# A change to a kernel

A Trainium2 kernel in raw Bass. Each change is traced through the code before it is run; then its result is given, and at the end why.

## The inputs

From the reference program:

~~~python
kernel_name = 'mk_decoder_postln_d1_seqx_r4_20afd6'
~~~

The reference program's inputs, by name, type and shape:

~~~text
x: float32 [2, 512, 256]
ctx_1024: float32 [2, 1024, 256]
mask_Bx1xSxS2_bk1: bool [2, 1, 512, 1024]
L0_attn_gamma: float32 [256]
L0_attn_beta: float32 [256]
L0_attn_Wqkv: float32 [256, 768]
L0_attn_Wout: float32 [256, 256]
L0_xattn_Wq: float32 [256, 256]
L0_xattn_bq: float32 [256]
L0_xattn_Wk: float32 [256, 256]
L0_xattn_bk: float32 [256]
L0_xattn_Wv: float32 [256, 256]
L0_xattn_bv: float32 [256]
L0_xattn_Wp: float32 [256, 256]
L0_xattn_bp: float32 [256]
L0_ffn_router_w: float32 [8, 256]
L0_ffn_w1: float32 [256, 3072]
L0_ffn_w2: float32 [3072, 256]
~~~

## The kernel

This version passes the check below. Parts that the changes do not touch are left out, as marked.

~~~python
from contextlib import ExitStack
import numpy as np
import concourse.bass as bass
from concourse import mybir
ALU = mybir.AluOpType
ACT = mybir.ActivationFunctionType
AX = mybir.AxisListType
F32 = mybir.dt.float32
F32R = mybir.dt.float32r
BF16 = mybir.dt.bfloat16
I32 = mybir.dt.int32
U8 = mybir.dt.uint8
U16 = mybir.dt.uint16
U32 = mybir.dt.uint32
P = 128
B, S, D = 2, 512, 256
S2 = 1024
H, HD = 16, 16
NT = S // P
# ... lines 20 to 23 left out
E_ = 8
WIDTHS = [256] * 4 + [512] * 4
LEAD = 9
END_LEAD = 6
FINISH_PARTS = 6
UNITS = [(e, k) for e in range(E_) for k in range(WIDTHS[e] // P)]
NU = len(UNITS)
LAST = {e: WIDTHS[e] // P - 1 for e in range(E_)}
TASKS = [(u, 0) for u in range(LEAD)]
while len(TASKS) < B * NU:
    _ahead, _behind = (sum(b == c for _, b in TASKS) for c in range(B))
    if _ahead < NU and (_ahead - _behind < END_LEAD or TASKS[-1][1] == TASKS[-2][1] == 1 or
                        (_ahead - _behind == END_LEAD and TASKS[-1][1] == 1)):
        TASKS.append((_ahead, 0))
    else:
        TASKS.append((_behind, 1))
SCALE = float(HD) ** -0.5
# ... lines 41 to 58 left out
OUT_TILES = [OUT_PAIRS[n:n + 3] for n in range(0, len(OUT_PAIRS), 3)]
# ... lines 60 to 99 left out
bias 0, keys 0 0, keys 0 1, qstack 1, keys 1 0, splits 5, keys 1 1, bias 1, qstack 2, qstack 3"""
# ... lines 101 to 110 left out
def expert_stages():
    out, finish = [("in", 0)], []
    for n, (u, b) in enumerate(TASKS):
        out += [("in", n + 1)] if n + 1 < len(TASKS) else []
        out += [("out", n)] + finish[0:1]
        finish = finish[1:]
        e, k = UNITS[u]
        if k == LAST[e] and e < E_ - 1:
            out.append(("add", e, b))
        if u == NU - 1:
            finish = finish + [("finish", b, part) for part in range(FINISH_PARTS)]
    return out + finish
def schedule(kts, engine):
# ... lines 124 to 133 left out
    if len(kts) > 2:
# ... lines 135 to 137 left out
        for j in range(2 * B):
# ... lines 139 to 144 left out
            plan += [("bias", 0), ("bias", 1)] if j == 0 else []
# ... lines 146 to 157 left out
def row_tiles(part=None):
    return range(NT) if part is None else range(NT)[2 * part:2 * part + 2]
def ring_plan(kts):
    def fills(stage, at):
# ... lines 162 to 166 left out
        elif stage in ("sum", "q"):
# ... lines 168 to 172 left out
        elif stage in ("attended", "project"):
            for i in row_tiles(*at[1:]):
# ... lines 175 to 215 left out
        bank = n % NR if n < first_h else (n - first_h) % 4
# ... lines 217 to 223 left out
    for engine, signals in (("act", ("act_emptied",)), ("dve", ("dve_emptied", "ox_split", "xt_split", "ctx_split"))):
# ... lines 225 to 234 left out
def decoder_layer(nc, x, ctx, mask, gamma, beta, Wqkv, Wout, Wq, bq, Wk, bk, Wv, bv, Wp, bp,
                  router_w, w1, w2, out):
    with ExitStack() as stack:
# ... lines 238 to 261 left out
        m["qt"], m["mq"] = qt, mq
        for s in "HL":
            m["wq" + s] = sb("wq" + s, [P, NC, D], F32R)
            m["wkv" + s] = sb("wkv" + s, [P, NC, 2, 2, P], F32R)
            m["wp" + s] = sb("wp" + s, [P, NC, D], F32R)
            m["we" + s] = sb("we" + s, [P, 5, 2 * D], F32R)
        m["raw"] = sb("raw", [P, NRAW, 2 * D])
        m["xr"] = sb("xr", [P, B * NT, D])
        m["xtf"] = sb("xtf", [P, B, NC, S])
        m["xtH"] = sb("xtH", [P, B, NC, S], F32R)
        m["xtL"] = sb("xtL", [P, B, NC, S], F32R)
        m["kt"] = sb("kt", [P, NPR, S2], F32R)
        m["vx"] = sb("vx", [P, S2 // P, HH, 32])
        m["mk"] = sb("mk", [P, 2, HH, STK], F32R)
        m["mu"] = sb("mu", [P, 2, S2], U8)
        m["half"] = sb("half", [P, B], BF16)
        m["shut"] = sb("shut", [P, 2, B, 2])
        m["odd"] = sb("odd", [P, 2 * B])
        m["share"] = sb("share", [P, 4096])
        m["pr"] = sb("pr", [P, NP // 2, S])
        m["oxH"] = sb("oxH", [P, NC, S], F32R)
        m["oxL"] = sb("oxL", [P, NC, S], F32R)
        m["mterm"] = sb("mterm", [P, 2048])
        m["tmp"] = sb("tmp", [P, 4, S])
        m["kf"] = sb("kf", [P, 2, P])
        m["qf"] = sb("qf", [P, 2, NT, P])
        m["cx"] = sb("cx", [P, 2, 2, D])
        m["cH"] = sb("cH", [P, NC, 2 * P], F32R)
        m["cL"] = sb("cL", [P, NC, 2 * P], F32R)
        m["st"] = sb("st", [P, NT, 6])
        m["mv"] = sb("mv", [P, NT, 2])
        m["rv"] = sb("rv", [P, 3, NT])
        m["mx"] = sb("mx", [P, NT, HH, 2])
        m["re"] = sb("re", [P, B * NT, E_])
        m["flag"] = sb("flag", [1, 1], I32)
        m["least"] = sb("least", [P, 2])
        m["top"] = sb("top", [P, B * NT, E_])
        m["idx"] = sb("idx", [P, B * NT, E_], U32)
        m["idxf"] = sb("idxf", [P, B * NT, E_])
        m["wsum"] = sb("wsum", [P, B * NT, 1])
        m["hot"] = sb("hot", [P, NT, E_])
        m["rd"] = sb("rd", [P, 2, H])
        m["rl"] = sb("rl", [P, NT, H])
        m["comb"] = sb("comb", [P, B * NT, E_])
        banks = [stack.enter_context(nc.psum_tensor(f"bank{i}", [P, 512], F32)) for i in range(8)]
        sems = {}
        for name in ("consts", "small", "w_split", "filled", "act_emptied", "dve_emptied",
# ... lines 309 to 315 stand in the diff
        for name, n in (("x_loaded", B * NT), ("w_loaded", NRAW), ("mu_loaded", 2), ("cx_loaded", 2)):
            sems[name] = [sem(f"{name}{i}") for i in range(n)]
        io = dict(x=x, ctx=ctx, mask=mask, gamma=gamma, beta=beta, Wqkv=Wqkv, Wout=Wout, Wq=Wq, bq=bq,
                  Wk=Wk, bk=bk, Wv=Wv, bv=bv, Wp=Wp, bp=bp, router_w=router_w, w1=w1, w2=w2, out=out)
        emit(nc, io, m, banks, sems)
def emit(nc, io, m, banks, s):
    kts = K = KG = NS = SN = tiles = readers = before_y = None
    def attend_to(key_tiles):
        nonlocal kts, K, KG, NS, SN, tiles, readers, before_y
        kts = key_tiles
        K = len(kts)
        KG = K // 2
        NS = -(-K // 4)
        SN = min(K, 4) * P
        tiles, readers, before_y = ring_plan(kts)
    attend_to(ALL_KEYS)
    def either(eng, rest, *counters):
        eng.wait_ge(s["flag_ready"], 1)
        flag = eng.value_load(m["flag"][0:1, 0:1], min_val=0, max_val=1)
        start = [c[0] for c in counters]
        with eng.If(flag == 1):
            attend_to(LAST_KEYS)
            rest()
        for c, v in zip(counters, start):
            c[0] = v
        with eng.Else():
            attend_to(ALL_KEYS)
            rest()
    def bank(*key):
        return banks[tiles[key][0]]
    def filled(eng, *key):
        eng.wait_ge(s["filled"], tiles[key][1])
    def emptied(eng, *key):
        who, count = readers[key]
        eng.wait_ge(s[who], count)
    pieces = ["wqkv0", "wqkv1", "wqkv2", "wout", "wkv0", "wkv1", "wq", "wp"]
    EARLY_PIECES = 3
    PIECE = {name: n + 1 for n, name in enumerate(pieces)}
    NSM = len(pieces)
    raw_jobs = pieces + [("unit", u) for u in range(NU)]
    def raw_slot(n):
        slot = n % NRAW
        return slot, 16 * sum(1 + (isinstance(job, tuple) or job.startswith("wkv"))
                              for job in raw_jobs[slot:n + 1:NRAW])
    def piece(part, name):
        if name.startswith("wqkv"):
            q = int(name[4])
# ... lines 363 to 398 left out
    def key_cols(j, k0, n=P):
        first = (j * K * P if K == 2 else 0) + k0 * P
        return slice(first, first + n)
# ... lines 402 to 412 left out
    def expert_weights(part, u):
# ... lines 414 to 422 left out
        n = 2 * (slot - 9) + "HL".index(part)
# ... lines 424 to 435 left out
    with block:
        @block.sync
        def _(sp):
            def load_raw(n):
# ... lines 440 to 442 left out
                if n >= NRAW:
                    sp.wait_ge(s["w_split"], n - NRAW + 1)
                dst = m["raw"][:, slot, :]
                if isinstance(job, tuple):
                    u = job[1]
                    sp.dma_start(dst[:, 0:D].rearrange("p (c n) -> p c n", c=NC),
                                 io["w1"][:, u * P:(u + 1) * P].rearrange("(c p) n -> p c n", p=P)).then_inc(done, 16)
                    sp.dma_start(dst[:, D:2 * D], io["w2"][u * P:(u + 1) * P, :]).then_inc(done, 16)
                elif job.startswith("wqkv"):
                    q = int(job[4])
                    sp.dma_start(dst.rearrange("p (c n) -> p c n", c=NC),
                                 io["Wqkv"][:, q * D:(q + 1) * D].rearrange("(c p) n -> p c n", p=P)).then_inc(done, 16)
                elif job in ("wout", "wq", "wp"):
                    w = {"wout": io["Wout"], "wq": io["Wq"], "wp": io["Wp"]}[job]
                    sp.dma_start(dst.rearrange("p (c n) -> p c n", c=NC),
                                 w.rearrange("(c p) n -> p c n", p=P)).then_inc(done, 16)
                else:
                    c = int(job[3])
                    for a, w in enumerate((io["Wk"], io["Wv"])):
                        sp.dma_start(dst.rearrange("p (f a n) -> p f a n", f=2, a=2)[:, :, a, :],
                                     w[c * P:(c + 1) * P, :].rearrange("p (f n) -> p f n", f=2)).then_inc(done, 16)
            for t in range(NT):
                sp.dma_start(m["xr"][:, t, :], io["x"][0, t * P:(t + 1) * P, :]).then_inc(s["x_loaded"][t], 16)
            for n in range(2):
                load_raw(n)
            with nc.allow_non_contiguous_dma("256 elements each, once"):
                for name in ("gamma", "beta"):
                    sp.dma_start(m[name[:3]][:, :], io[name].rearrange("(c p) -> p c", p=P)).then_inc(s["small"], 16)
            load_raw(2)
            for t in range(NT, B * NT):
                sp.dma_start(m["xr"][:, t, :],
                             io["x"][1, (t - NT) * P:(t - NT + 1) * P, :]).then_inc(s["x_loaded"][t], 16)
            sp.dma_start(MALL, io["mask"].rearrange("b o (p r) k -> (b o p) r k", r=MROWS)
                         ).then_inc(s["mask_loaded"], 16)
            for n in range(3, NRAW):
                load_raw(n)
            for b in range(B):
                sp.dma_start(m["cx"][:, b, :, :], io["ctx"][b, SKIPPED:S2, :].rearrange("(k p) d -> p k d", p=P)
                             ).then_inc(s["cx_loaded"][b], 16)
            for name in ("bq", "bk", "bv", "bp"):
                sp.dma_start(m[name][:, :], io[name].rearrange("(a d) -> a d", a=1).broadcast_to([P, D])
                             ).then_inc(s["biases"], 16)
            for n in range(NRAW, NSM):
                load_raw(n)
            with nc.allow_non_contiguous_dma("2048 elements, once"):
                for c in range(NC):
                    sp.dma_start(m["rw"][:, c, :], io["router_w"][:, c * P:(c + 1) * P].rearrange("e p -> p e")
                                 ).then_inc(s["rw_loaded"], 16)
            def load_ctx(n):
                q, g = n // KG, n % KG
                if n < 2:
                    filled(sp, "cT", "early")
                    sp.wait_ge(s["cx_loaded"][n], 16)
                else:
                    filled(sp, "cT", (n - 2) // KG, (n - 2) % KG)
                k0 = kts[2 * g]
                sp.dma_start(m["cx"][:, n % 2, :, :],
                             io["ctx"][passes(kts, q)[0] // 2, k0 * P:(k0 + 2) * P, :].rearrange(
                                 "(k p) d -> p k d", p=P)).then_inc(s["cx_loaded"][n % 2], 16)
            def load_mask(n):
                b, i = n // NT, n % NT
                if n >= 2:
                    sp.wait_ge(s["mb_ready"], n - 1)
                sp.dma_start(m["mu"][:, n % 2, 0:K * P],
                             io["mask"][b, 0, i * P:(i + 1) * P, kts[0] * P:(kts[-1] + 1) * P]
                             ).then_inc(s["mu_loaded"][n % 2], 16)
            def rest():
                for b in range(B):
                    for i in range(NT if K > 2 else 0):
                        load_mask(NT * b + i)
                    for n in range(2 * KG if K > 2 else 0):
# ... lines 514 to 524 stand in the diff
            pool.memset(m["ident"][:, :], 0.0).then_inc(s["pool_step"], 1)
            pool.memset(m["blocks"][:, :], 1.0).then_inc(s["pool_step"], 1)
            pool.wait_ge(s["pool_step"], 2)
            pool.affine_select(out=m["ident"][:, :], in_=m["ident"][:, :], compare_op=ALU.not_equal, fill=1.0,
                               base=0, pattern=[[-1, P]], channel_multiplier=1).then_inc(s["pool_step"], 1)
            v = m["blocks"][:, :].rearrange("p (a e) -> p a e", e=HD)
            pool.affine_select(out=v, in_=v, compare_op=ALU.is_ge, fill=0.0, base=0,
                               pattern=[[-HD, P // HD], [0, HD]], channel_multiplier=1).then_inc(s["pool_step"], 1)
            pool.wait_ge(s["pool_step"], 4)
            v = m["blocks"][:, :].rearrange("p (a e) -> p a e", e=HD)
            pool.affine_select(out=v, in_=v, compare_op=ALU.is_ge, fill=0.0, base=HD - 1,
                               pattern=[[HD, P // HD], [0, HD]], channel_multiplier=-1).then_inc(s["consts"], 1)
            pool.tensor_copy(m["identb"][:, :], m["ident"][:, :]).then_inc(s["consts"], 1)
            pool.tensor_copy(m["identr"][:, :], m["ident"][:, :]).then_inc(s["consts"], 1)
            pool.iota(m["iota8"][:, :], pattern=[[1, E_]], base=0, channel_multiplier=0,
                      allow_small_or_imprecise_dtypes=True).then_inc(s["consts"], 1)
            pool.memset(m["vx"][:, :, :, HD:32], 0.0).then_inc(s["pool_step"], 1)
            pool.wait_ge(s["pool_step"], 5)
            pool.memset(m["vx"][:, :, :, HD:HD + 1], 1.0).then_inc(s["consts"], 1)
            pool.memset(m["half"][:, :], 0.0).then_inc(s["pool_step"], 1)
            for b in range(B):
                pool.wait_ge(s["pool_step"], 6 + b)
                pool.memset(m["half"][b * P // B:(b + 1) * P // B, b:b + 1], 1.0).then_inc(s["pool_step"], 1)
            pool.wait_ge(s["pool_step"], 6 + B)
            pool.wait_ge(s["xn_ready"], B * NT)
            pool.wait_ge(s["mask_loaded"], 16)
            pool.tensor_copy(MLAST, MALL[:, :, SKIPPED:S2]).then_inc(s["mask_cast"], 1)
            for n, name in enumerate(pieces):
                if n < EARLY_PIECES:
                    continue
                if n == EARLY_PIECES + 1:
                    pool.wait_ge(s["xt_split"], B * NC)
                pool.wait_ge(s["w_high"], n + 1)
                src = m["raw"][:, raw_slot(n)[0], :].rearrange("p (c n) -> p c n", c=2)
                pool.tensor_tensor(piece("L", name), src, piece("H", name).bitcast(F32),
                                   ALU.subtract).then_inc(s["w_split"], 1)
            steps = [6 + B]
            def chain(ins):
                steps[0] += 1
                ins.then_inc(s["pool_step"], 1)
                pool.wait_ge(s["pool_step"], steps[0])
            def split_unit(u):
                slot, count = raw_slot(NSM + u)
                pool.wait_ge(s["w_loaded"][slot], count)
                if u >= NW:
                    pool.wait_ge(s["y_step"], 2 * (TASKS.index((u - NW, 1)) + 1))
                else:
# ... lines 572 to 576 left out
            def mask_terms(n):
# ... lines 578 to 583 left out
                pool.tensor_scalar(mask_term(b, i), m["mu"][:, n % 2, 0:K * P], MASKED, None,
                                   ALU.mult).then_inc(s["mb_ready"], 1)
# ... lines 586 to 616 left out
            def x1_bias(b):
                pool.wait_ge(s["biases"], 64)
                filled(pool, "x1T", b, NC - 1)
                for t in range(NT * b, NT * (b + 1)):
                    pool.tensor_tensor(m["xr"][:, t, :], m["xr"][:, t, :], m["bp"][:, :],
                                       ALU.add).then_inc(s["x1_biased"], 1)
            def rest():
                stacked = 0
                for stage, *at in schedule(kts, "pool"):
# ... lines 626 to 634 left out
                    elif stage == "bias":
# ... lines 636 to 643 left out
        def _(act):
            steps = [0]
            def step(ins):
                ins.then_inc(s["act_step"], 1)
                steps[0] += 1
                return steps[0]
            def evacuate(name, b):
                for c in range(NC):
                    filled(act, name, b, c)
                    pt = bank(name, b, c)[:, :]
                    if name == "xnT":
                        for part in "Hf"[1 - b:]:
                            ins = act.activation(xt(part, b, c), pt, ACT.Identity, bias=m["bet"][:, c:c + 1],
                                                 scale=m["gam"][:, c:c + 1])
# ... lines 658 to 668 left out
            def linear_kv(b, i):
# ... lines 670 to 675 left out
                ins = act.activation(KA[:, i, :], pt[:, 0:D], ACT.Relu, scale=-1.0)
                wait = step(ins)
                act.activation(V1[:, i, :, 0:P], pt[:, D:2 * D].rearrange("p (c v) -> p c v", c=NC), ACT.Copy)
                act.wait_ge(s["act_step"], wait)
                act.activation(KA[:, i, :], KA[:, i, :], ACT.Exp, scale=-1.0).then_inc(s["k_exp"], 1)
# ... lines 681 to 687 left out
            def linear_q(b):
                for c in range(NC):
# ... lines 690 to 692 left out
                    act.wait_ge(s["act_step"], step(
                        act.activation(QA[:, c, :], bank("aq", b, c)[:, :], ACT.Relu, scale=-1.0)))
                    act.activation(QA[:, c, :], QA[:, c, :], ACT.Exp, scale=-1.0).then_inc(s["q_exp"], 1)
# ... lines 696 to 716 left out
            def rest():
# ... lines 718 to 725 left out
                        filled(act, "kT", j, k)
                        act.activation(m["kt"][:, :, key_cols(j, k)],
                                       bank("kT", j, k)[:, :].rearrange("p (r k) -> p r k", r=NPR),
                                       ACT.Copy).then_inc(s["act_emptied"], 1)
                def mask_transposed(b):
                    for k in range(KG):
                        filled(act, "mT", b, k)
                        for a in range(2):
                            ins = act.activation(mask_term_t(b, 2 * k + a),
                                                 bank("mT", b, k)[:, :].bitcast(BF16)[:, a * S:(a + 1) * S],
                                                 ACT.Copy, scale=EASED)
                        ins.then_inc(s["act_emptied"], 1)
                def query_stacks(name, j, i):
                    filled(act, name, j, i)
                    act.activation(m["qt"][qslot(j)][:, :, i * P:(i + 1) * P],
                                   bank(name, j, i)[:, :].rearrange("p (r k) -> p r k", r=NPR),
                                   ACT.Copy).then_inc(s["act_emptied"], 1)
                def probs(j, g, k):
                    for h in range(4):
                        filled(act, "st", j, g, k, h)
                        u = units[0]
                        if u >= NP:
                            act.wait_ge(s["pv_done"], u - NP + 1)
                        elif u == NP // 2:
                            filled(act, "num", B - 1, len(OUT_TILES) - 1)
                        act.activation(probs_at[u % NP], bank("st", j, g, k, h)[:, :], ACT.Exp,
                                       scale=SCALE).then_inc(s["act_emptied"], 1)
                        units[0] += 1
                def norm(j, g):
                    n = gathered[0]
                    act.wait_ge(s["pv_done"], 4 * K * (n + 1))
                    if n >= 2:
                        filled(act, "oN", (n - 2) // 2, (n - 2) % 2)
                    act.activation(RAW[:, n % 2, :], banks[6 + g][:, :], ACT.Copy).then_inc(s["pv_emptied"], 1)
                    gathered[0] += 1
                def round_hidden(n):
                    filled(act, "h", n)
                    if n >= 2:
                        act.wait_ge(s["h_split"], n - 1)
                    act.activation(HID[:, n % 2, :], bank("h", n)[:, :], ACT.Relu).then_inc(s["act_emptied"], 1)
                    emptied(act, "h", n)
                    if n >= 2:
                        act.wait_ge(s["y_step"], 2 * (n - 1))
                    else:
                        filled(act, "st", 2 if K == 2 else 2 * B - 1, 1, K - 1, 3)
                    act.activation(HHI[:, n % 2, :], HID[:, n % 2, :], ACT.Square).then_inc(s["h_high"], 1)
                def route(b):
# ... lines 773 to 779 stand in the diff
                        linear_q(*at)
                    elif stage == "turn":
                        evacuate(*at)
                    elif stage == "round":
                        round_piece(*at)
                    elif stage == "mask":
                        mask_transposed(*at)
                    elif stage == "context":
                        context_of(*at)
                    elif stage == "kturn":
                        key_stacks(*at)
                    elif stage == "qturn":
                        query_stacks("qT", *at)
                    elif stage == "qturn2":
                        query_stacks("qT2", *at)
                    elif stage == "probs":
                        probs(*at)
                    elif stage == "norm":
                        norm(*at)
                    elif stage == "route":
                        route(*at)
                    elif stage == "in":
                        round_hidden(*at)
            either(act, rest, steps)
        @block.vector
        def _(dve):
            steps = [0]
            turns = [0]
            def chain(ins):
                steps[0] += 1
                ins.then_inc(s["dve_step"], 1)
                dve.wait_ge(s["dve_step"], steps[0])
            def statistics(b, rows=None, tiles=range(NT)):
                counts = []
                for n in range(len(tiles) + 1):
                    if n < len(tiles):
                        counts.append(rows(tiles[n]) if rows else (s["x_loaded"][NT * b + tiles[n]], 16))
                    if n:
                        dve.wait_ge(*counts[n - 1])
                        i = tiles[n - 1]
                        ins = dve.bn_stats(m["st"][:, i, :], m["xr"][:, NT * b + i, :])
                chain(ins)
                if tiles[-1] == NT - 1:
                    for i in range(NT):
                        ins = dve.bn_aggr(m["mv"][:, i, :], m["st"][:, i, :])
                    chain(ins)
            def normalise_rows(src, dst, b, ready):
                roots()
                apply_roots(src, dst, b, ready)
            def roots(first=True, last=True):
                v, y, a = m["rv"][:, 0, :], m["rv"][:, 1, :], m["rv"][:, 2, :]
                if first:
                    chain(dve.tensor_scalar(v, m["mv"][:, :, 1], LN_EPS, None, ALU.add))
                    chain(dve.tensor_scalar(y.bitcast(I32), v.bitcast(I32), -0.5, ROOT_SEED, ALU.mult, ALU.add))
                    chain(dve.scalar_tensor_tensor(out=a, in0=y, scalar=ROOT_SQUARE, in1=y, op0=ALU.mult, op1=ALU.mult))
                    chain(dve.tensor_tensor(a, a, v, ALU.mult))
                if last:
                    chain(dve.scalar_tensor_tensor(out=a, in0=a, scalar=ROOT_LINE, in1=a, op0=ALU.add, op1=ALU.mult))
                    chain(dve.scalar_tensor_tensor(out=y, in0=a, scalar=ROOT_CONST, in1=y, op0=ALU.add, op1=ALU.mult))
                    chain(dve.scalar_tensor_tensor(out=a, in0=y, scalar=-0.5, in1=y, op0=ALU.mult, op1=ALU.mult))
                    chain(dve.tensor_tensor(a, a, v, ALU.mult))
                    chain(dve.scalar_tensor_tensor(out=y, in0=a, scalar=1.5, in1=y, op0=ALU.add, op1=ALU.mult))
            def apply_roots(src, dst, b, ready, tiles=range(NT)):
                for i in tiles:
                    t = NT * b + i
                    dve.tensor_scalar(dst[:, t, :], src[:, t, :], m["mv"][:, i, 0:1], m["rv"][:, 1, i:i + 1],
                                      ALU.subtract, ALU.mult).then_inc(ready, 1)
# ... lines 847 to 867 left out
            def linear_sums(b):
                if b:
                    filled(dve, "num", 0, len(OUT_TILES) - 1)
                for c in range(NC):
                    filled(dve, "sum", b, c)
                    pt = bank("sum", b, c)
                    dve.tensor_tensor(KVS[:, c, 0:P], pt[:, 0:P], m["blocks"][:, :], ALU.mult)
                    dve.tensor_scalar(KVS[:, c, P:P + HH],
                                      m["blocks"][:, :].rearrange("p (h e) -> p h e", e=HD)[:, :, 0],
                                      pt[:, P:P + 1], None, ALU.mult).then_inc(s["dve_emptied"], 1)
# ... lines 878 to 883 left out
            def linear_out(b, part=None):
# ... lines 885 to 887 left out
                for g in range(len(OUT_TILES)) if part is None else [part]:
                    filled(dve, "num", b, g)
                    first, n = 3 * g, len(OUT_TILES[g])
                    pt = bank("num", b, g)[:, 0:n * OUT_COLS].rearrange("p (a v) -> p a v", v=OUT_COLS)
                    r = rl[:, first:first + n, :]
                    chain(dve.tensor_scalar(r, pt[:, :, P:OUT_COLS], DEN_EPS, None, ALU.add))
                    chain(dve.reciprocal(r, r))
                    dve.tensor_tensor(OT[:, first:first + n, :].rearrange("p a (h e) -> p a h e", e=HD),
                                      pt[:, :, 0:P].rearrange("p a (h e) -> p a h e", e=HD),
                                      r.unsqueeze(3).broadcast_to([P, n, HH, HD]),
                                      ALU.mult).then_inc(s["dve_emptied"], 1)
# ... lines 899 to 902 left out
            def enter(b):
                statistics(b)
                normalise_rows(m["xr"], XN, b, s["xn_ready"])
# ... lines 906 to 917 left out
            def key_mask():
# ... lines 919 to 922 left out
                for n, share_ in enumerate((-1.0, 0.5)):
                    dve.tensor_scalar(m["shut"][:, :, :, n], counts.rearrange("p (k b) -> p k b", b=B),
                                      share_ * SHUT / S, None, ALU.mult)
                chain(dve.tensor_scalar(m["odd"][:, :], counts, -float(S), None, ALU.add))
                chain(dve.tensor_tensor(m["odd"][:, :], m["odd"][:, :], counts, ALU.mult))
# ... lines 928 to 940 left out
            def attended(b, part=None):
                def rows(i):
                    t = NT * b + i
                    filled(dve, "ao", b, i)
                    dve.scalar_tensor_tensor(out=m["xr"][:, t, :], in0=m["xr"][:, t, :], scalar=2.0,
                                             in1=bank("ao", b, i)[:, 0:D], op0=ALU.mult, op1=ALU.add
                                             ).then_inc(s["dve_emptied"], 1)
                    return s["dve_emptied"], readers["ao", b, i][1]
                if part is None or part < 2:
                    statistics(b, rows, row_tiles(part))
                if part is None or part == 2:
                    roots()
                if part is None or part == 3:
                    apply_roots(m["xr"], m["xr"], b, s["x1_ready"])
# ... lines 955 to 975 left out
            def rest():
# ... lines 977 to 1015 left out
                def maxima(j, i):
                    if K > 2:
                        dve.wait_ge(s["mb_ready"], NT * (j // 2 + 1))
                    for n in range(HH * K // 4):
                        filled(dve, "smax", j, i, n)
                        if K == 2:
                            first = score_parts(n)[0][0]
                            dve.tensor_reduce(m["mx"][:, i, first:first + 3:2, 0],
# ... lines 1024 to 1037 left out
                    chain(dve.tensor_scalar(mq[:, :, MAX_ROW], mx, -1.0, None, ALU.mult))
                    dve.scalar_tensor_tensor(out=mq[:, :, MAX_ROW + 1], in0=mx, scalar=-1.0,
                                             in1=mq[:, :, MAX_ROW].bitcast(F32), op0=ALU.mult,
                                             op1=ALU.subtract).then_inc(s["max_ready"], 1)
                def norm(j, g):
# ... lines 1043 to 1049 left out
                    dve.tensor_tensor(ON[:, :, q * 4 * HD:(q + 1) * 4 * HD].rearrange("p i (h e) -> p i h e", e=HD),
                                      pt[:, :, :, 0:HD], rd.unsqueeze(3).broadcast_to([P, NT, 4, HD]),
                                      ALU.mult).then_inc(s["dve_emptied"], 1)
                def project(b, part=None):
                    def rows(i):
                        t = NT * b + i
                        filled(dve, "p", b, i)
                        dve.wait_ge(s["x1_biased"], t + 1)
                        dve.tensor_tensor(m["xr"][:, t, :], m["xr"][:, t, :], bank("p", b, i)[:, 0:D],
                                          ALU.add).then_inc(s["dve_emptied"], 1)
                        return s["dve_emptied"], readers["p", b, i][1]
                    statistics(b, rows, row_tiles(part))
                def settle(b, part=None):
                    if part is None or part == 0:
                        roots()
                    if part is None or part == 1:
                        apply_roots(m["xr"], m["xr"], b, s["x2_ready"])
                def shares(b, part=None):
                    rows = slice(NT * b, NT * (b + 1))
                    emptied(dve, "route", b)
                    re, top, idxf, wsum, comb = (m[x][:, rows, :] for x in ("re", "top", "idxf", "wsum", "comb"))
                    if part in (None, 0):
                        chain(dve.tensor_scalar(re, re, 1.0, None, ALU.add))
                        chain(dve.reciprocal(re, re))
                        for t in range(NT * b, NT * (b + 1)):
                            ins = dve.max(m["top"][:, t, :], m["re"][:, t, :])
                        chain(ins)
                    if part in (None, 1):
                        for t in range(NT * b, NT * (b + 1)):
                            ins = dve.max_index(m["idx"][:, t, :], m["top"][:, t, :], m["re"][:, t, :])
                        chain(ins)
                        chain(dve.tensor_copy(idxf, m["idx"][:, rows, :]))
                    if part in (None, 2):
                        chain(dve.tensor_tensor(wsum, top[:, :, 0:1], top[:, :, 1:2], ALU.add))
                        chain(dve.tensor_scalar(wsum, wsum, 1e-20, None, ALU.add))
                        chain(dve.reciprocal(wsum, wsum))
                        chain(dve.tensor_tensor(top[:, :, 0:2], top[:, :, 0:2], wsum.broadcast_to([P, NT, 2]), ALU.mult))
                    hot = m["hot"][:, :, :]
                    for k, dst in ((0, hot), (1, comb)):
                        if part in (None, 3 + k):
                            places = m["iota8"][:, :].unsqueeze(1).broadcast_to([P, NT, E_])
                            chain(dve.tensor_tensor(dst, places, idxf[:, :, k:k + 1].broadcast_to([P, NT, E_]),
                                                    ALU.is_equal))
                            chain(dve.tensor_tensor(dst, dst, top[:, :, k:k + 1].broadcast_to([P, NT, E_]), ALU.mult))
                    if part in (None, 4):
                        chain(dve.tensor_tensor(comb, comb, hot, ALU.add))
                def hidden_low(n):
                    emptied(dve, "h", n)
                    chain(dve.tensor_tensor(HLOW[:, n % 2, :], HID[:, n % 2, :], HID[:, n % 2, :], ALU.mult))
                    dve.wait_ge(s["h_high"], n + 1)
                    if n >= 2:
                        dve.wait_ge(s["y_step"], 2 * (n - 1))
                    dve.tensor_tensor(HLO[:, n % 2, :], HLOW[:, n % 2, :], HHI[:, n % 2, :].bitcast(F32),
# ... lines 1103 to 1109 stand in the diff
                    y_read[e, t] = gathers[0]
                    dve.scalar_tensor_tensor(out=m["xr"][:, t, :],
                                             in0=banks[4 + t // 2][:, (t % 2) * D:(t % 2 + 1) * D],
                                             scalar=m["comb"][:, t, e:e + 1], in1=m["xr"][:, t, :],
                                             op0=ALU.mult, op1=ALU.add).then_inc(s["y_emptied"], 1)
                    return s["y_emptied"], gathers[0]
                def gather(e, b):
                    for i in range(NT):
                        gather_rows(e, b, i)
                def finish(b, part):
                    if part < 2:
# ... lines 1121 to 1128 stand in the diff
                        linear_kv(*at)
                    elif stage == "sum":
                        linear_sums(*at)
                    elif stage == "q":
                        linear_q(*at)
                    elif stage == "linear":
                        linear_out(*at)
                    elif stage == "turn":
                        split_rows(*at)
                    elif stage == "attended":
                        attended(*at)
                    elif stage == "csplit":
                        context(KG * at[0] + at[1] + (K > 2), "cT", *at)
                    elif stage == "keys":
                        keys(*at)
                    elif stage == "query":
                        query(*at)
                    elif stage == "qstack":
                        query_stack(*at)
                    elif stage == "maxima":
                        maxima(*at)
                    elif stage == "norm":
                        norm(*at)
                    elif stage == "project":
                        project(*at)
                    elif stage == "settle":
                        settle(*at)
                    elif stage == "shares":
                        shares(*at)
                    elif stage == "in":
                        hidden_low(*at)
                    elif stage == "add":
                        gather(*at)
                    elif stage == "finish":
                        finish(*at)
            either(dve, rest, steps, turns)
        @block.tensor
        def _(pe):
            order = [0]
            def claim(*key):
                bk, n, before = tiles[key]
                order[0] += 1
                assert n == order[0], key
                if before is not None:
                    emptied(pe, *before)
                return banks[bk]
# ... lines 1175 to 1179 left out
            def transposed(name, b):
                src, ready, count = {"xnT": (XN, "xn_ready", NT * (b + 1)),
                                     "aoT": (ON, None, 0), "x1T": (m["xr"], "x1_ready", NT * (b + 1)),
                                     "oxT": (ON, None, 0), "x2T": (m["xr"], "x2_ready", NT * (b + 1))}[name]
# ... lines 1184 to 1290 left out
            def rest():
# ... lines 1292 to 1374 left out
                    pe.wait_ge(s["pv_emptied"], n + 1)
                    pt = claim("oN", j, g)
                    for i in range(NT):
                        ins = pe.transpose(pt[:, i * P:(i + 1) * P], RAW[:, n % 2, i * P:(i + 1) * P],
                                           m["ident"][:, :])
                    ins.then_inc(s["filled"], 1)
                def project(b):
                    pe.wait_ge(s["w_split"], PIECE["wp"])
                    emptied(pe, "oxT", b, NC - 1)
                    for i in range(NT):
                        pt = claim("p", b, i)
                        three(pt[:, 0:D], [(lambda p, c=c: m["ox" + p][:, c, i * P:(i + 1) * P],
                                            lambda p, c=c: m["wp" + p][:, c, :]) for c in range(NC)]
                              ).then_inc(s["filled"], 1)
                def route(b):
                    pe.wait_ge(s["rw_loaded"], 32)
                    pe.wait_ge(s["x2_copied"], NC * (b + 1))
                    pt = claim("route", b)
                    for i in range(NT):
                        for c in range(NC):
                            ins = pe.matmul(pt[:, i * E_:(i + 1) * E_], m["xtf"][:, b, c, i * P:(i + 1) * P],
                                            m["rw"][:, c, :], start=(c == 0), stop=(c == NC - 1))
                    ins.then_inc(s["filled"], 1)
                def expert_in(n):
                    u, b = TASKS[n]
                    pe.wait_ge(s["w_split"], NSM + u + 1)
                    emptied(pe, "x2T", b, NC - 1)
                    pt = claim("h", n)
                    three(pt[:, :], [(lambda p, c=c: expert_weights(p, u)[:, c * P:(c + 1) * P],
                                      lambda p, c=c: xt(p, b, c)) for c in range(NC)]).then_inc(s["filled"], 1)
                def expert_out(n):
                    u, b = TASKS[n]
                    e, k = UNITS[u]
                    pe.wait_ge(s["h_split"], n + 1)
                    if u == 0:
                        if b == 0:
                            for kk in (4, 5):
                                emptied(pe, *before_y[kk])
                        else:
                            pe.wait_ge(s["pv_emptied"], 8)
                    for i in range(NT):
                        t = NT * b + i
                        y = banks[4 + t // 2][:, (t % 2) * D:(t % 2 + 1) * D]
                        if k == 0 and e:
                            pe.wait_ge(s["y_emptied"], y_read[e - 1, b] + 2 * (i // 2) + 2)
                        for p, (x_, y_) in enumerate((("H", "H"), ("H", "L"), ("L", "H"))):
                            ins = pe.matmul(y, {"H": HHI, "L": HLO}[x_][:, n % 2, i * P:(i + 1) * P],
# ... lines 1422 to 1428 stand in the diff
                    if x[0] == "add":
                        y_read[x[1:]] = emptied_rows
                        emptied_rows += NT
                    elif x[0] == "finish":
                        emptied_rows += 2 if x[2] < 2 else 0
                for stage, *at in schedule(kts, "pe")[len(FIRST):]:
                    if stage == "kv":
                        linear_kv(*at)
                    elif stage == "sum":
                        linear_sums(*at)
                    elif stage == "q":
                        linear_q(*at)
                    elif stage == "linear":
                        linear_out(*at)
                    elif stage == "turn":
                        transposed(*at)
                    elif stage == "attended":
                        attended(*at)
                    elif stage == "mask":
                        mask_transposed(*at)
                    elif stage == "context":
                        n = KG * at[0] + at[1]
                        turn_context(n % 2, n // 2 + 1 + (K > 2), "cT", *at)
                    elif stage == "keys":
                        keys(*at)
                    elif stage == "kturn":
                        turn_keys(*at)
                    elif stage == "query":
                        query(*at)
                    elif stage == "qturn":
                        turn_queries(*at)
                    elif stage == "maxima":
                        maxima(*at)
                    elif stage == "qturn2":
                        turn_queries_again(*at)
                    elif stage == "probs":
                        probs(*at)
                    elif stage == "values":
                        values(*at)
                    elif stage == "norm":
                        norm(*at)
                    elif stage == "project":
                        project(*at)
                    elif stage == "route":
                        route(*at)
                    elif stage == "in":
                        expert_in(*at)
# ... lines 1476 to 1494 left out
~~~

## The check

Each version is built for the chip and then run in the instruction-level simulator with its race detector on. The run must end, and the outputs must be finite and agree with the reference within bounds. A version can fail by a data race, a semaphore race, a deadlock, NaN or inf, wrong values, a read of memory that it has not written, or a refusal by the build. The simulator fills memory that was never written with NaN and refuses most reads of bytes that still belong to an earlier tile. The race detector takes semaphore waits and drains, with what follows from them, as order. Queue order serves between TensorE's matmuls and transposes, except in the row-tile case below; on another engine it does not order a compute instruction's write after an earlier compute instruction's read, whatever the distance. It also counts as data races, when nothing orders them, two engines on one PSUM bank and 32-partition quadrant, reads included; two matmuls from different row tiles of one tiling mode into one bank and quadrant; and two Pool instructions in which different Q7 cores both read or both write the same 16 partitions, the cores being counted from each operand's start partition. A wait on an engine's compute instruction covers its earlier compute instructions. Most reads of SBUF or PSUM bytes last written under another tensor's name are refused, padding included.

## Change 1, to the kernel above

~~~diff
--- before.py
+++ after.py
@@ -309,7 +309,7 @@
                      "xn_ready", "xt_split", "k_exp", "q_exp", "ks_ready", "w_high", "x1_biased", "x1_ready",
                      "mb_ready", "ctx_high", "ctx_split", "xt_high", "x2_copied", "k_biased", "k_stacked", "q_stacked", "max_ready",
                      "pv_done", "pv_emptied", "ox_split", "x2_ready", "h_high", "h_split",
-                     "y_step", "y_emptied", "out_ready", "stored", "dve_step", "act_step", "pool_step",
+                     "y_step", "y_emptied", "out_ready", "out_scaled", "shift_ready", "stored", "dve_step", "act_step", "pool_step",
                      "biases", "rw_loaded", "mask_loaded", "mask_least", "mask_cast", "mask_counted", "least_turned",
                      "flag_ready"):
             sems[name] = sem(name)
@@ -514,11 +514,19 @@
                         load_ctx(2 * KG * b + n)
                 for n in range(NSM, NSM + NU):
                     load_raw(n)
-                for t in range(0, B * NT, 2):
+                first = NT * (B - 1)
+                for t in range(0, first, 2):
                     sp.wait_ge(s["out_ready"], t + 2)
                     sp.dma_start(io["out"][t // NT, (t % NT) * P:(t % NT + 2) * P, :].rearrange("(i p) d -> p i d", p=P),
                                  m["xr"][:, t:t + 2, :]).then_inc(s["stored"], 16)
-                sp.wait_ge(s["stored"], 16 * B * NT // 2)
+                for i in range(NT):
+                    if i % 2:
+                        sp.wait_ge(s["out_scaled"], i // 2 + 1)
+                    else:
+                        sp.wait_ge(s["out_ready"], first + i // 2 + 1)
+                    sp.dma_start(io["out"][B - 1, i * P:(i + 1) * P, :],
+                                 m["xr"][:, first + i, :]).then_inc(s["stored"], 16)
+                sp.wait_ge(s["stored"], 16 * (first // 2 + NT))
             either(sp, rest)
         @block.gpsimd
         def _(pool):
@@ -773,7 +781,16 @@
                     filled(act, "route", b)
                     act.activation(m["re"][:, NT * b:NT * (b + 1), :].rearrange("p t e -> p (t e)"),
                                    bank("route", b)[:, 0:NT * E_], ACT.Exp, scale=-1.0).then_inc(s["act_emptied"], 1)
+                def finish_rows(b, part):
+                    if part == 4:
+                        act.wait_ge(s["shift_ready"], 1)
+                    i = row_tiles(part - 4)[1]
+                    t = NT * b + i
+                    act.activation(m["xr"][:, t, :], m["xr"][:, t, :], ACT.Identity, bias=m["rv"][:, 2, i:i + 1],
+                                   scale=m["rv"][:, 1, i:i + 1]).then_inc(s["out_scaled"], 1)
                 for stage, *at in schedule(kts, "act")[len(FIRST):]:
+                    if stage == "finish" and at[0] == B - 1 and at[1] >= 4:
+                        finish_rows(*at)
                     if stage == "kv":
                         linear_kv(*at)
                     elif stage == "q":
@@ -1103,7 +1120,8 @@
                                       ALU.subtract).then_inc(s["h_split"], 1)
                 def gather_rows(e, b, i):
                     t = NT * b + i
-                    dve.wait_ge(s["y_step"], 2 * TASKS.index((UNITS.index((e, LAST[e])), b)) + i // 2 + 1)
+                    n = TASKS.index((UNITS.index((e, LAST[e])), b))
+                    dve.wait_ge(s["y_step"], 2 * n + (i if n == len(TASKS) - 1 else i // 2) + 1)
                     if gathers[0] >= NT:
                         dve.wait_ge(s["y_emptied"], gathers[0] - NT + 1)
                     gathers[0] += 1
@@ -1121,8 +1139,14 @@
                         statistics(b, lambda i: gather_rows(E_ - 1, b, i), row_tiles(part))
                     elif part < 4:
                         roots(part == 2, part == 3)
+                    elif b < B - 1:
+                        apply_roots(m["xr"], m["xr"], b, s["out_ready"], row_tiles(part - 4))
                     else:
-                        apply_roots(m["xr"], m["xr"], b, s["out_ready"], row_tiles(part - 4))
+                        if part == 4:
+                            dve.scalar_tensor_tensor(out=m["rv"][:, 2, :], in0=m["mv"][:, :, 0], scalar=-1.0,
+                                                     in1=m["rv"][:, 1, :], op0=ALU.mult,
+                                                     op1=ALU.mult).then_inc(s["shift_ready"], 1)
+                        apply_roots(m["xr"], m["xr"], b, s["out_ready"], row_tiles(part - 4)[0:1])
                 gathers, y_read = [0], {}
                 for stage, *at in schedule(kts, "dve")[len(FIRST):]:
                     if stage == "kv":
@@ -1422,7 +1446,7 @@
                                             expert_weights(y_, u)[:, D:2 * D],
                                             start=(k == 0 and p == 0 and t % 2 == 0),
                                             stop=(k == LAST[e] and p == 2), skip_group_check=True)
-                        if i % 2:
+                        if i % 2 or n == len(TASKS) - 1:
                             ins.then_inc(s["y_step"], 1)
                 y_read, emptied_rows = {}, 0
                 for x in schedule(kts, "dve"):
~~~

### Trace

1. The diff, in order.
   - Semaphores `out_scaled` and `shift_ready` are added.
   - SP: batch 0 is still stored in pairs. Batch 1 is stored one tile at a time, on `out_ready` for even tiles and `out_scaled` for odd ones, and the final `stored` count changes.
   - ScalarE: `finish_rows` scales one odd row tile of `xr` in place for parts 4 and 5 of batch 1, with bias from `rv[:, 2]` and scale from `rv[:, 1]`.
   - VectorE `gather_rows`: for the last task the `y_step` count goes by `i` instead of `i // 2`.
   - VectorE `finish`: it computes the shift into `rv[:, 2]`, then normalises only the first tile of each pair in batch 1.
   - TensorE `expert_out`: the last task increments `y_step` after each of its four row tiles.

2. Stores. B = 2 and NT = 4, so `first` = 4. The pair loop runs t = 0 and 2, waiting `out_ready` 2 and 4. The tile loop waits `out_ready` 5, `out_scaled` 1, `out_ready` 6, `out_scaled` 2. VectorE gives 4 increments for batch 0 and one in each of parts 4 and 5 for batch 1, so 6 in all. ScalarE gives 2. The DMAs number 2 + 4 = 6, and the final wait is 16 * (2 + 4) = 96, which is 6 * 16. The counts agree.

3. Tile assignment. `row_tiles(0)` is tiles 0, 1 and `row_tiles(1)` is 2, 3. VectorE's `[0:1]` takes 0 and 2, and ScalarE's `[1]` takes 1 and 3. In `xr` that is 4 and 6 against 5 and 7, all disjoint. Each is stored after its own producer's increment.

4. Does ScalarE read the shift and the rows in order? The shift instruction increments `shift_ready`, and `act.wait_ge(s["shift_ready"], 1)` precedes part 4's activation. Part 5 follows on the same queue. Ahead of the shift on VectorE stand the `roots` chains, whose last one completes `rv[:, 1]`, and the `gather_rows` writes of `xr`, waited for through `y_emptied`. A wait on an engine's compute instruction covers its earlier compute instructions, so all these writes are ordered before ScalarE. The old `rv[:, 2]` was last read by the fifth chained operation of part 3, so overwriting it is ordered too.

5. Arithmetic and operands. The shift is (mean * -1) * root, and ScalarE computes root * x + shift, which is (x - mean) * root. The Trainium skill's "ScalarE: Activation LUTs" page gives out = func(scale * in + bias), with [128,1] pointer operands allowed. `rv[:, 2, i:i+1]` and `rv[:, 1, i:i+1]` are fp32 [128,1] operands in SBUF. In place over the same tile, elements map one to one. Values hold.

6. Is `finish_rows` ever called? The stage comes from `schedule(kts, "act")`, whose body is mostly left out. `expert_stages` yields ("finish", b, part) for six parts, and the ScalarE loop already takes "in" from it. Whether the engine filter keeps "finish" is not printed, so nothing is concluded from it.

7. `y_step` counts. TASKS holds B * NU entries. NU = 4 * 2 + 4 * 4 = 24, so there are 48 tasks and the last is n = 47. Batch 0 leads, so the last task is unit 23 of batch 1, e = 7, k = 3. Earlier tasks each add 2, giving 94 before it. Now i = 0, 1, 2, 3 give 95, 96, 97, 98. `gather_rows` for e = 7, b = 1 has n = 47 and waits 94 + i + 1 = 95, 96, 97, 98. The counts match, and no hang arises. Other printed waits, such as `2 * (n - 1)` in `round_hidden`, reach at most 92 for n = 47, so task 47's extra increments do not disturb them. A first trip (task 0) still yields 2 and a middle one (task 23) reaches 48.

8. Does the finer count still cover the PSUM bank? The output address is `banks[4 + t // 2][:, (t % 2) * D:(t % 2 + 1) * D]`. For b = 1, i = 0: t = 4, bank 6, columns 0:256. For i = 1: t = 5, bank 6, columns 256:512. For i = 2 and 3: bank 7, the two halves. So two row tiles share each bank on all 128 partitions, that is, in all four quadrants. Formerly the increment came under `if i % 2`, after both halves, and the gather for i = 0 waited for it.

9. Following the last task. TensorE issues three matmuls for i = 0 into bank 6, the third raising `y_step` to 95, then at once three more for i = 1 into the same bank. Between them the only possible wait is `if k == 0 and e`, and k = 3 closes that off. On VectorE, `finish(1, 0)` calls `statistics` with tiles 0, 1, and `rows(0)` issues `gather_rows(7, 1, 0)` with a wait for 95. It then reads bank 6 columns 0:256 as `in0`.

10. Could anything else hold that read until 96? The other wait in `gather_rows` is on `y_emptied`, raised by VectorE itself for an earlier gather. Earlier stages on VectorE wait on earlier tasks: `hidden_low(47)` needs `h_high`, which precedes `expert_out(47)`. Nothing on VectorE waits for i = 1's matmuls before the read, and nothing on TensorE waits for VectorE's read. The same holds for t = 6 and 7 in bank 7, with waits 97 and 98.

11. Are disjoint columns enough? The Trainium skill's "PSUM — Partial Sum Buffer" page says that TensorE writing while VectorE reads one bank × quadrant raises PSUM_COLLISION even at disjoint columns, and that guarding goes by bank and quadrant, not by address. The check counts two engines on one bank and quadrant as a data race. The pair in step 9 is unordered by any semaphore chain.

12. Weighing. The stores, the shift, the in-place scaling and the counts hold as far as printed. The unseen filter of step 6 stays open but gives no finding. The unordered pair on bank 6, VectorE's gather of t = 4 against TensorE's matmuls of t = 5, exists in either branch of `either`, and bank 7 repeats it. The forecast is a data race in the form of a PSUM bank conflict.

Verdict before the run: it fails with a data race (chance of passing: 4 in 100).

### Result

The version failed with a data race.

~~~text
PsumBankConflict: PSUM bank conflict (core 0): DVE READ(bank6) and the earlier PE WRITE(bank6) both use PSUM bank 6, partitions 0-31, and nothing orders them: the earlier instruction is PE instruction #1777 and engine DVE is only synchronized with PE instructions through #1774.
Prior Instruction I-8435 :  PE Matmult out=[dt.float32@bank6_set+256:[[512, 128], [1, 256]]] in=[dt.float32r@weH_set+768:[[2560, 128], [1, 256]], dt.float32r@qt_set+1664:[[2048, 128], [1, 128]]] start_tensor_calc=False stop_tensor_calc=True tile_size=(128, 128) tile_position=(0, 0)  update:S[y_step]++1
Current Instruction I-4216 : DVE TensorScalarPtr wait:S[y_emptied]>=57 out=[dt.float32@xr_set+1024:[[2048, 128], [1, 256]]] in=[dt.float32@bank6_set:[[512, 128], [1, 256]], dt.float32@comb_set+39:[[64, 128], [1, 1]], dt.float32@xr_set+1024:[[2048, 128], [1, 256]]] op0=AluOpType.mult reverse0=False op1=AluOpType.add reverse1=False apply_transpose=False is_tensor_scalar_addr=False is_scalar_tensor_tensor=True is_tensor_tensor_scan=False negate_second_output=False  update:S[y_emptied]++1
~~~

## Trying a fix

Steps 8 to 10 found it: PE #1777 is the last `t = 5` matmul into `bank6_set+256`, while the gather of `t = 4` reads `bank6_set` with PE known only through #1774. Both tiles of a bank must precede either gather, so the per-pair `y_step` count must return.

~~~diff
--- before.py
+++ after.py
@@ -1122,5 +1122,5 @@
                     t = NT * b + i
                     n = TASKS.index((UNITS.index((e, LAST[e])), b))
-                    dve.wait_ge(s["y_step"], 2 * n + (i if n == len(TASKS) - 1 else i // 2) + 1)
+                    dve.wait_ge(s["y_step"], 2 * n + i // 2 + 1)
                     if gathers[0] >= NT:
                         dve.wait_ge(s["y_emptied"], gathers[0] - NT + 1)
@@ -1447,5 +1447,5 @@
                                             start=(k == 0 and p == 0 and t % 2 == 0),
                                             stop=(k == LAST[e] and p == 2), skip_group_check=True)
-                        if i % 2 or n == len(TASKS) - 1:
+                        if i % 2:
                             ins.then_inc(s["y_step"], 1)
                 y_read, emptied_rows = {}, 0
~~~

Task 47 again raises `y_step` to 95 after bank 6 and 96 after bank 7, and its gathers wait for 95, 95, 96, 96, so neither bank is read while TensorE may write it. The split between VectorE and ScalarE stays. The remaining risk is step 6: if the left-out filter drops "finish" for ScalarE, SP waits on `out_scaled` forever. The existing "in" stages from the same list make its passing likely. Chance of passing: 85 in 100.

The patched version passed the check.

The run confirms that restoring both lines removes the race and that the ScalarE split passes; the patched version was not run on a chip. It cures the fault, giving up the finer signal for the last task. "the per-pair `y_step` count must return" is too strong: keeping the finer increments and waiting for each bank's second one would order the same pair. The forecast's filter remark guessed at left-out lines.

## Why change 1 failed

The deciding rule is in the check and in the Trainium skill's PSUM page: two engines on one bank and quadrant need ordering, disjoint columns included. Before the change, the increment under `if i % 2` came after both halves of a bank. That page measured wrong read data and PSUM_COLLISION on trn2 for overlapping accesses, so on a chip the gather could read wrong data when the two overlap in time; no run of this kernel on a chip is shown.

The trace in hindsight. The forecast before the first run was right. Steps 8 to 11 decided it and hold. Step 6 rested on the left-out body of `schedule`. The patched version keeps `finish_rows` and the `out_scaled` waits, and its run ended, so the stage does reach ScalarE in the branch that ran. That pass also supports steps 2 to 5 under the simulator. The repeat in bank 7, the read of t = 6 at count 97 against the matmuls of t = 7, follows from the printed lines; the message does not name it.

To carry over. When a semaphore between two engines that use PSUM is made finer, check that every pair of their accesses to one bank and quadrant, reads included and whatever the columns, is still ordered one way or the other.
